# Completion signalling of the per-batch Gram matmuls, and the VectorE and ScalarE waits that consume it, in a fused hypergraph-conv, attention and STU kernel

A Trainium2 kernel in raw Bass, reviewed for correctness before it was run.

## The reference

~~~python
import numpy as np
import jax
import jax.numpy as jnp
def _softmax(x, axis=-1):
    return jax.nn.softmax(x, axis=axis)
def _gelu(x):
    return jax.nn.gelu(x, approximate=True)
def _silu(x):
    return jax.nn.silu(x)
def _sigmoid(x):
    return jax.nn.sigmoid(x)
def _layernorm(x, axis=-1, eps=1e-05):
    m = jnp.mean(x, axis=axis, keepdims=True)
    v = jnp.var(x, axis=axis, keepdims=True)
    return (x - m) / jnp.sqrt(v + eps)
def _scatter_add(tgt, idx, src, axis=0):
    return tgt.at[idx].add(src)
def _segment_sum(src, seg, n):
    return jax.ops.segment_sum(src, seg, n)
kernel_name = 'mk_conv_attn_hybrid_d2_conv_nchw128_r4_2dc75a'
def setup_inputs(seed: int=0):
    np.random.seed(seed)
    _w = jnp.asarray
    def _rec_inputs():
        import jax
        import jax.numpy as jnp
        _gk = jax.random.key(seed)
        x = -0.0005207 + 1.001 * jax.random.normal(jax.random.fold_in(_gk, 1), (4, 32, 16, 16), jnp.float32)
        return x
    x = _rec_inputs()
    def _L0_conv_setup():
        import jax, jax.numpy as jnp
        import numpy as np
        THRESHOLD = 16.0
        BN_EPS = 1e-05
        key = jax.random.key(seed)
        k_x, k_w, k_b, k_g, k_be = jax.random.split(key, 5)
        B, C, H, W = (4, 32, 16, 16)
        C2 = 32
        x = jax.random.normal(k_x, (B, C, H, W), dtype=jnp.float32)
        W_fc = jax.random.normal(k_w, (C2, C), dtype=jnp.float32) * (1.0 / np.sqrt(C))
        b_fc = jax.random.normal(k_b, (C2,), dtype=jnp.float32) * 0.01
        gamma = jnp.ones((C2,), dtype=jnp.float32) + 0.1 * jax.random.normal(k_g, (C2,), dtype=jnp.float32)
        beta = 0.1 * jax.random.normal(k_be, (C2,), dtype=jnp.float32)
        return {'x': x, 'W_fc': W_fc, 'b_fc': b_fc, 'gamma': gamma, 'beta': beta}
    _L0_conv_all = _L0_conv_setup()
    _L0_conv_in = {k: v for k, v in _L0_conv_all.items() if k in ('W_fc', 'b_fc', 'gamma', 'beta')}
    del _L0_conv_all
    def _L1_attn_setup():
        import jax, jax.numpy as jnp
        import numpy as np
        key = jax.random.key(seed)
        x = jax.random.normal(key, (4, 1024, 32), dtype=jnp.float32)
        return {'x': x}
    _L1_attn_all = _L1_attn_setup()
    _L1_attn_in = {k: v for k, v in _L1_attn_all.items() if k in ()}
    del _L1_attn_all
    def _L1_ffn_setup():
        import jax, jax.numpy as jnp
        import numpy as np
        PADDED_SL = 2048
        TEMPERATURE = 1.0
        SIGMA_POW = 0.25
        def _stu_conv(phi, u, n):
            b, sl, d = u.shape
            sgn = jnp.where(jnp.arange(sl) % 2 == 0, 1.0, -1.0).astype(u.dtype)
            sgn3 = sgn[None, :, None]
            Vf = jnp.fft.rfft(phi, n=n, axis=0)
            Uf_p = jnp.fft.rfft(u, n=n, axis=1)
            Uf_m = jnp.fft.rfft(u * sgn3, n=n, axis=1)
            U_plus = jnp.fft.irfft(Vf[None, :, :, None] * Uf_p[:, :, None, :], n=n, axis=1)[:, :sl]
            U_minus = jnp.fft.irfft(Vf[None, :, :, None] * Uf_m[:, :, None, :], n=n, axis=1)[:, :sl]
            U_minus = U_minus * sgn[None, :, None, None]
            return (U_plus, U_minus)
        def _compute_spectral(u, sigma, phi, Mpp, Mpm):
            U_plus, U_minus = _stu_conv(phi, u, PADDED_SL)
            s = sigma ** SIGMA_POW
            out = jnp.einsum('btkd,k,kde->bte', U_plus, s, Mpp)
            out = out + jnp.einsum('btkd,k,kde->bte', U_minus, s, Mpm)
            return out
        def _compute_ar_u(Mu, u):
            sl = u.shape[1]
            out = jnp.zeros(u.shape[:2] + (Mu.shape[-1],), dtype=u.dtype)
            for i in range(Mu.shape[0]):
                ui = jnp.pad(u, ((0, 0), (i, 0), (0, 0)))[:, :sl]
                out = out + jnp.einsum('btd,de->bte', ui, Mu[i])
            return out
        def _stu(u, sigma, phi, Mu, Mpp, Mpm):
            return _compute_spectral(u, sigma, phi, Mpp, Mpm) + _compute_ar_u(Mu, u)
        key = jax.random.key(seed)
        ks = jax.random.split(key, 8)
        b, sl, d, K, k_u = (2, 1024, 32, 16, 3)
        x = jax.random.normal(ks[0], (b, sl, d), dtype=jnp.float32)
        sigma = jax.random.uniform(ks[1], (K,), dtype=jnp.float32, minval=0.001, maxval=1.0)
        phi = jax.random.normal(ks[2], (sl, K), dtype=jnp.float32) / np.sqrt(sl)
        M_u = jax.random.normal(ks[3], (4, k_u, d, d), dtype=jnp.float32) * 0.02
        M_phi_plus = jax.random.normal(ks[4], (4, K, d, d), dtype=jnp.float32) * 0.02
        M_phi_minus = jax.random.normal(ks[5], (4, K, d, d), dtype=jnp.float32) * 0.02
        log_weights = jnp.ones((4,), dtype=jnp.float32)
        u01 = jax.random.uniform(ks[6], (4,), dtype=jnp.float32, minval=1e-06, maxval=1.0 - 1e-06)
        gumbel = -jnp.log(-jnp.log(u01))
        return {'x': x, 'sigma': sigma, 'phi': phi, 'M_u': M_u, 'M_phi_plus': M_phi_plus, 'M_phi_minus': M_phi_minus, 'log_weights': log_weights, 'gumbel': gumbel}
    _L1_ffn_all = _L1_ffn_setup()
    _L1_ffn_in = {k: v for k, v in _L1_ffn_all.items() if k in ('sigma', 'phi', 'M_u', 'M_phi_plus', 'M_phi_minus', 'log_weights', 'gumbel')}
    del _L1_ffn_all
    return {'x': x, 'L0_conv_W_fc': _L0_conv_in['W_fc'], 'L0_conv_b_fc': _L0_conv_in['b_fc'], 'L0_conv_gamma': _L0_conv_in['gamma'], 'L0_conv_beta': _L0_conv_in['beta'], 'L1_ffn_sigma': _L1_ffn_in['sigma'], 'L1_ffn_phi': _L1_ffn_in['phi'], 'L1_ffn_M_u': _L1_ffn_in['M_u'], 'L1_ffn_M_phi_plus': _L1_ffn_in['M_phi_plus'], 'L1_ffn_M_phi_minus': _L1_ffn_in['M_phi_minus'], 'L1_ffn_log_weights': _L1_ffn_in['log_weights'], 'L1_ffn_gumbel': _L1_ffn_in['gumbel']}
def reference(x, L0_conv_W_fc, L0_conv_b_fc, L0_conv_gamma, L0_conv_beta, L1_ffn_sigma, L1_ffn_phi, L1_ffn_M_u, L1_ffn_M_phi_plus, L1_ffn_M_phi_minus, L1_ffn_log_weights, L1_ffn_gumbel):
    import jax
    import jax.numpy as jnp
    def _L0_conv_ref(x, W_fc, b_fc, gamma, beta):
        import jax, jax.numpy as jnp
        import numpy as np
        THRESHOLD = 16.0
        BN_EPS = 1e-05
        b, c, h, w = x.shape
        xf = x.reshape(b, c, h * w).transpose(0, 2, 1)
        sq = jnp.sum(xf * xf, axis=-1)
        d2 = sq[:, :, None] + sq[:, None, :] - 2.0 * jnp.einsum('bic,bjc->bij', xf, xf)
        dist = jnp.sqrt(jnp.maximum(d2, 0.0))
        incidence = (dist < THRESHOLD).astype(x.dtype)
        xe = jnp.einsum('bnc,dc->bnd', xf, W_fc) + b_fc
        deg_e = jnp.sum(incidence, axis=1)
        edge = jnp.einsum('bve,bvc->bec', incidence, xe)
        edge = jnp.where(deg_e > 0, 1.0 / deg_e, 0.0)[:, :, None] * edge
        deg_v = jnp.sum(incidence, axis=2)
        vert = jnp.einsum('bve,bec->bvc', incidence, edge)
        vert = jnp.where(deg_v > 0, 1.0 / deg_v, 0.0)[:, :, None] * vert
        out = vert + xf
        out = out.transpose(0, 2, 1).reshape(b, -1, h, w)
        mean = jnp.mean(out, axis=(0, 2, 3))
        var = jnp.var(out, axis=(0, 2, 3))
        y = (out - mean[None, :, None, None]) * jax.lax.rsqrt(var[None, :, None, None] + BN_EPS)
        y = gamma[None, :, None, None] * y + beta[None, :, None, None]
        return y * jax.nn.sigmoid(y)
    def _L1_attn_ref(x):
        import jax, jax.numpy as jnp
        import numpy as np
        scores = jnp.einsum('bsd,btd->bst', x, x)
        attn_weights = jax.nn.softmax(scores, axis=-1)
        return jnp.einsum('bst,btd->bsd', attn_weights, x)
    def _L1_ffn_ref(x, sigma, phi, M_u, M_phi_plus, M_phi_minus, log_weights, gumbel):
        import jax, jax.numpy as jnp
        import numpy as np
        PADDED_SL = 2048
        TEMPERATURE = 1.0
        SIGMA_POW = 0.25
        def _stu_conv(phi, u, n):
            b, sl, d = u.shape
            sgn = jnp.where(jnp.arange(sl) % 2 == 0, 1.0, -1.0).astype(u.dtype)
            sgn3 = sgn[None, :, None]
            Vf = jnp.fft.rfft(phi, n=n, axis=0)
            Uf_p = jnp.fft.rfft(u, n=n, axis=1)
            Uf_m = jnp.fft.rfft(u * sgn3, n=n, axis=1)
            U_plus = jnp.fft.irfft(Vf[None, :, :, None] * Uf_p[:, :, None, :], n=n, axis=1)[:, :sl]
            U_minus = jnp.fft.irfft(Vf[None, :, :, None] * Uf_m[:, :, None, :], n=n, axis=1)[:, :sl]
            U_minus = U_minus * sgn[None, :, None, None]
            return (U_plus, U_minus)
        def _compute_spectral(u, sigma, phi, Mpp, Mpm):
            U_plus, U_minus = _stu_conv(phi, u, PADDED_SL)
            s = sigma ** SIGMA_POW
            out = jnp.einsum('btkd,k,kde->bte', U_plus, s, Mpp)
            out = out + jnp.einsum('btkd,k,kde->bte', U_minus, s, Mpm)
            return out
        def _compute_ar_u(Mu, u):
            sl = u.shape[1]
            out = jnp.zeros(u.shape[:2] + (Mu.shape[-1],), dtype=u.dtype)
            for i in range(Mu.shape[0]):
                ui = jnp.pad(u, ((0, 0), (i, 0), (0, 0)))[:, :sl]
                out = out + jnp.einsum('btd,de->bte', ui, Mu[i])
            return out
        def _stu(u, sigma, phi, Mu, Mpp, Mpm):
            return _compute_spectral(u, sigma, phi, Mpp, Mpm) + _compute_ar_u(Mu, u)
        T = x.shape[1]
        outs = []
        for i, frac in enumerate((1, 2, 4, 8)):
            xi = x[:, :T // frac]
            si = _stu(xi, sigma, phi, M_u[i], M_phi_plus[i], M_phi_minus[i])
            si = jnp.pad(si, ((0, 0), (0, T - si.shape[1]), (0, 0)))
            outs.append(si)
        y_soft = jax.nn.softmax((log_weights + gumbel) / TEMPERATURE)
        y_hard = jax.nn.one_hot(jnp.argmax(y_soft), 4, dtype=y_soft.dtype)
        weights = y_hard - jax.lax.stop_gradient(y_soft) + y_soft
        stacked = jnp.stack(outs, axis=-1)
        return jnp.sum(stacked * weights, axis=-1)
    def _gn(v, G=32, eps=1e-05):
        B_, C_, H_, W_ = v.shape
        g = v.reshape(B_, G, C_ // G, H_, W_)
        m = jnp.mean(g, axis=(2, 3, 4), keepdims=True)
        s = jnp.var(g, axis=(2, 3, 4), keepdims=True)
        return ((g - m) / jnp.sqrt(s + eps)).reshape(v.shape)
    def _ln_c(v, eps=1e-06):
        m = jnp.mean(v, axis=1, keepdims=True)
        s = jnp.var(v, axis=1, keepdims=True)
        return (v - m) / jnp.sqrt(s + eps)
    def _ln_t(v, eps=1e-05):
        m = jnp.mean(v, axis=-1, keepdims=True)
        s = jnp.var(v, axis=-1, keepdims=True)
        return (v - m) / jnp.sqrt(s + eps)
    def _to_tokens(v):
        B_, C_, H_, W_ = v.shape
        return v.reshape(B_, C_, H_ * W_).transpose(0, 2, 1)
    def _from_tokens(t, like):
        B_, C_, H_, W_ = like.shape
        return t.transpose(0, 2, 1).reshape(B_, C_, H_, W_)
    x = x + _L0_conv_ref(_gn(x), L0_conv_W_fc, L0_conv_b_fc, L0_conv_gamma, L0_conv_beta)
    t = _to_tokens(x)
    t = t + _L1_attn_ref(_ln_t(t))
    t = t + _L1_ffn_ref(_ln_t(t), L1_ffn_sigma, L1_ffn_phi, L1_ffn_M_u, L1_ffn_M_phi_plus, L1_ffn_M_phi_minus, L1_ffn_log_weights, L1_ffn_gumbel)
    x = _from_tokens(t, x)
    return x
_drawn_inputs = setup_inputs
def setup_inputs(seed=0):
    import zlib
    import numpy as np
    out = dict(_drawn_inputs(seed))
    spreads = {'L1_ffn_log_weights': (1.0, 0.2)}
    factors = {'L0_conv_W_fc': 8.0, 'L0_conv_b_fc': 8.0, 'L1_ffn_sigma': 2.881}
    for name, (base, spread) in spreads.items():
        noise = np.random.default_rng([zlib.crc32(name.encode()), seed]).standard_normal(out[name].shape)
        drawn = base * np.exp(spread * noise) if base else spread * noise
        out[name] = jnp.asarray(drawn.astype(out[name].dtype))
    for name, factor in factors.items():
        out[name] = (out[name] * factor).astype(out[name].dtype)
    return out
~~~

## The kernel before

This version failed with a data race:

~~~text
PsumBankConflict: PSUM bank conflict (core 0): DVE READ(quad) and the earlier PE WRITE(quad) both use PSUM bank 5, partitions 0-31, and nothing orders them: the earlier instruction is PE instruction #24 and engine DVE is only synchronized with PE instructions through #23. Two engines may not access one 2048-byte PSUM bank within the same 32-partition quadrant at the same time, reads included and whether or not their bytes overlap (here partitions 0-127 on PE and 0-127 on DVE): the bank is one single-ported RAM per partition and the hardware does not arbitrate. On trn2 the NEFF runs to completion and NRT reports TRAINIUM_NC_ERROR_TYPE_PSUM_COLLISION (NRT_EXEC_COMPLETED_WITH_ERR, code 1004), a colliding read can return corrupted data and a colliding Activation or DVE write is mostly dropped; measured for every pairing of a PE write, an Activation read or write and a DVE read or write in one block, clean across quadrants and across banks. Order the two with a semaphore wait, or put them on different banks. (neuron-cc's scheduler fences such pairs, in a pass concourse does not run; Tile serializes the accesses to each PSUM bank.)
Prior Instruction I-228 :  PE Matmult out=[dt.float32@quad_set+768:[[2048, 128], [1, 256]]] in=[dt.float32@h_set+8192:[[256, 32], [1, 256]], dt.float32@h_set+8320:[[256, 32], [1, 128]]] start_tensor_calc=True stop_tensor_calc=True tile_size=(32, 128) tile_position=(32, 0)  update:S[s_gram]++1
[cut]
~~~

~~~python
from contextlib import ExitStack
import numpy as np
import concourse.bass as bass
from concourse import mybir
ALU = mybir.AluOpType
ACT = mybir.ActivationFunctionType
F32 = mybir.dt.float32
F16 = mybir.dt.float16
I32 = mybir.dt.int32
AX_X = mybir.AxisListType.X
RMAX = bass.bass_isa.ReduceOp.max
B, C, T = 4, 32, 256
P = B * C
HT = T // 2
NX = 4
K = 16
NTAU = 3
PH = P // C
T4 = T // PH
NPAIR = C // 2
BN_EPS = 1e-5
GN_EPS = 1e-5
LN_EPS = 1e-5
RADIUS2 = 16.0 ** 2
USCALE = 256.0
GTOP = 2.0 ** 13
IDENT, CENTER_BD, CENTER_ALL, SAME_C, REP_K = (n * P for n in range(5))
SIGN = 5 * P
COL32 = SIGN + T
BMASK = COL32 + B
NCONST = BMASK + B * 6
P_WT, P_BIAS, P_GAMMA, P_BETA, P_SIGMA, P_LOGW, P_GUMBEL = 0, P, 2 * P, 2 * P + 1, 2 * P + 2, 2 * P + 3, 2 * P + 7
P_EXPERT = P_GUMBEL + NX
P_RANK = P_EXPERT + NX
NSMALL = P_RANK + NX
SPOTS = dict(silu=2, ln1=2, z=4, scores=4, av=4, ln2=0)
WARM_START, WARM_LN2, WARM_VAR = 8, 2, 5
def stu_hybrid_kernel(nc, x, consts, small, mfilt, phi4, mu4, out):
    with ExitStack() as ctx:
        def sb(name, shape, dt=F32):
            return ctx.enter_context(nc.sbuf_tensor(name, shape, dt))
        sems = {}
        def sem(name):
            if name not in sems:
                sems[name] = ctx.enter_context(nc.semaphore("s_" + name))
            return sems[name]
        bank = [ctx.enter_context(nc.psum_tensor(f"bank{i}", [P, 512], F32)) for i in range(4)]
        quad = ctx.enter_context(nc.psum_tensor("quad", [P, 4, 512], F32))
        chainA, chainB, gbank = bank[0], bank[1], bank[2:4]
        x_sb = sb("x_sb", [P, T])
        cst = sb("cst", [P, NCONST])
        sml = sb("sml", [P, NSMALL])
        m_sb = sb("m_sb", [P, C * C])
        phi_sb = sb("phi_sb", [P, T])
        phis = sb("phis", [P, T])
        mu_sb = sb("mu_sb", [P, NX, T])
        halfblk = sb("halfblk", [P, B, P], F16)
        hq = sb("hq", [P, 2, T], F16)
        busy = sb("busy", [P, 512], F16)
        spare = sb("spare", [P, 1])
        cover = sb("cover", [P, NX])
        maskp = sb("maskp", [P, B, T4])
        mbd = sb("mbd", [P, C, PH, C])
        eps = sb("eps", [P, 4])
        lg = sb("lg", [P, 8 * NX])
        tiny = sb("tiny", [P, 32])
        rw = sb("rw", [P, P])
        amax = sb("amax", [P, 4])
        gmax = sb("gmax", [P, 4])
        gh = sb("gh", [P, T4, PH, C], F16)
        gl = sb("gl", [P, T4, PH, C], F16)
        g01 = sb("g01", [P, T])
        st = sb("st", [P, 8])
        h = sb("h", [P, T])
        hsq = sb("hsq", [P, T])
        sqj = sb("sqj", [P, B, T])
        thr = sb("thr", [P, 2, B])
        hgraph = sb("hgraph", [P, B, 2, T])
        deg = sb("deg", [P, 2, B])
        rdeg = sb("rdeg", [P, 2, B])
        rdegb = sb("rdegb", [P, 2, B, C])
        rdegc = sb("rdegc", [P, T])
        xe = sb("xe", [P, 2, P])
        edgec = sb("edgec", [P, T])
        edget = sb("edget", [P, 2, B, C])
        conv = sb("conv", [P, T])
        bnst = sb("bnst", [P, B, 6])
        y = sb("y", [P, T])
        th = sb("th", [P, T])
        x1 = sb("x1", [P, T])
        xm = sb("xm", [P, T])
        sq = sb("sq", [P, T])
        std = sb("std", [P, 8])
        rstd = sb("rstd", [P, 8])
        rstdb = sb("rstdb", [P, 2, B, C])
        z = sb("z", [P, T])
        zt = sb("zt", [P, 2, B, C])
        e_sb = sb("e_sb", [P, B, 2, T])
        den = sb("den", [P, 2, B])
        o_sb = sb("o_sb", [P, T])
        t2 = sb("t2", [P, T])
        u32 = sb("u32", [P, T])
        u2 = sb("u2", [P, 2, B, T4], F16)
        yb = sb("yb", [P, 2, B, T4])
        res = sb("res", [P, T])
        ident = cst[:, IDENT:IDENT + P]
        logits, expl, soft, onehot, wts = (lg[:, n * NX:(n + 1) * NX] for n in range(5))
        lmax, lsum, smax, ws, sig, sc, isc, p2, wsel = (tiny[:, n:n + 1] for n in range(9))
        lrec, bnd, fmax = tiny[:, 9:10], tiny[:, 10:11], tiny[:, 11:12]
        ltmp = lg[:, 5 * NX:6 * NX]
        mean, var, gstd, grstd = (st[:, n:n + 1] for n in range(4))
        bnaff = sb("bnaff", [P, 8])
        bstd, brstd, ba, bb, ba2, bb2 = (bnaff[:, n + 2:n + 3] for n in range(6))
        rs6 = sb("rs6", [P, 6])
        cs6 = sb("cs6", [P, 6])
        block = ctx.enter_context(nc.Block())
        def spots(name):
            names = list(SPOTS)
            a = sum(SPOTS[n] for n in names[:names.index(name)])
            return range(a, a + SPOTS[name])
        assert sum(SPOTS.values()) == NPAIR
        @block.sync
        def _(sp):
            sp.dma_start(x_sb[:, :], x).then_inc(sem("x_in"), 16)
            sp.dma_start(cst[:, :], consts).then_inc(sem("const_in"), 16)
            sp.dma_start(phi_sb[:, :], phi4).then_inc(sem("phi_in"), 16)
            sp.dma_start(mu_sb[:, :, :], mu4.rearrange("p (i f) -> p i f", i=NX)).then_inc(sem("mu_in"), 16)
            sp.wait_ge(sem("res"), 1)
            sp.dma_start(out, res[:, :]).then_inc(sem("out"), 16)
            sp.wait_ge(sem("out"), 16)
        @block.gpsimd
        def _(pool):
            pool.memset(halfblk[:, :, :], 0.0).then_inc(sem("zero"), 1)
            pool.wait_ge(sem("zero"), 1)
            for b in range(B):
                pool.memset(halfblk[32 * b:32 * b + 32, b, :], 0.5).then_inc(sem("halfblk"), 1)
            pool.wait_ge(sem("halfblk"), B)
            pool.memset(mbd[:, :, :, :], 0.0).then_inc(sem("zero"), 1)
            pool.wait_ge(sem("mu_in"), 16)
            pool.wait_ge(sem("wts"), 1)
            pool.wait_ge(sem("zero"), 2)
            for i in range(NX):
                pool.tensor_scalar(mu_sb[:, i, :], mu_sb[:, i, :], wts[:, i:i + 1], 0.0, ALU.mult, ALU.add)\
                    .then_inc(sem("muw"), 1)
            for i in range(1, NX):
                pool.wait_ge(sem("muw"), NX + i - 1)
                pool.tensor_tensor(mu_sb[:, 0, :], mu_sb[:, 0, :], mu_sb[:, i, :], ALU.add).then_inc(sem("muw"), 1)
            pool.wait_ge(sem("amax"), 4)
            pool.partition_all_reduce(gmax[:, :], amax[:, :], P, RMAX).then_inc(sem("gmax"), 1)
            pool.wait_ge(sem("scale"), 1)
            pool.wait_ge(sem("gmax"), 1)
            pool.tensor_scalar(mu_sb[:, 1, :], mu_sb[:, 0, :], sc, 0.0, ALU.mult, ALU.add).then_inc(sem("ars"), 1)
            pool.wait_ge(sem("ars"), 1)
            pool.wait_ge(sem("g_low"), NPAIR)
            ghv = gh[:, 0:2, :, :].rearrange("p m r e -> p (m r e)")
            glv = gl[:, 0:2, :, :].rearrange("p m r e -> p (m r e)")
            pool.tensor_tensor(g01[:, :], ghv, glv, ALU.add).then_inc(sem("g01"), 1)
            pool.wait_ge(sem("g01"), 1)
            pool.tensor_tensor(g01[:, :], g01[:, :], mu_sb[:, 1, :], ALU.add).then_inc(sem("g01"), 1)
            pool.wait_ge(sem("g01"), 2)
            pool.tensor_scalar(ghv, g01[:, :], 1.0, 0.0, ALU.mult, ALU.add).then_inc(sem("g01"), 1)
            pool.wait_ge(sem("g01"), 3)
            pool.tensor_tensor(glv, g01[:, :], ghv, ALU.subtract).then_inc(sem("g_ready"), 1)
        @block.scalar
        def _(act):
            act.dma_start(sml[:, :], small).then_inc(sem("small_in"), 16)
            act.dma_start(m_sb[:, :], mfilt).then_inc(sem("m_in"), 16)
            def tables(func):
                act.activation(spare[:, :], eps[:, 0:1], func)
            def g_high(name):
                for q in spots(name):
                    act.wait_ge(sem("g_psum"), q + 1)
                    act.activation(gh[:, :, :, 2 * q:2 * q + 2].rearrange("p m r e -> p e (m r)"),
                                   gbank[q % 2][:, :].rearrange("p (e f) -> p e f", e=2), ACT.Copy)\
                       .then_inc(sem("g_high"), 1)
            act.wait_ge(sem("eps"), 1)
            tables(ACT.Sqrt)
            act.wait_ge(sem("gn_mv"), 1)
            act.activation(gstd, var, ACT.Sqrt, bias=eps[:, 0:1]).then_inc(sem("gn_std"), 1)
            act.wait_ge(sem("small_in"), 16)
            act.activation(sig, sml[:, P_SIGMA:P_SIGMA + 1], ACT.Sqrt).then_inc(sem("sig"), 1)
            act.wait_ge(sem("sig"), 1)
            act.activation(sig, sig, ACT.Sqrt).then_inc(sem("sig"), 1)
            act.wait_ge(sem("h"), 1)
            act.activation(hq[:, 0, :], h[:, :], ACT.Square).then_inc(sem("hsq_high"), 1)
            act.wait_ge(sem("logits"), 1)
            act.activation(expl, ltmp, ACT.Exp).then_inc(sem("expl"), 1)
            for n, bk in enumerate((chainA, chainB)):
                act.wait_ge(sem("sqj_psum"), n + 1)
                act.activation(sqj[:, 2 * n:2 * n + 2, :], bk[:, :].rearrange("p (b t) -> p b t", b=2), ACT.Copy)\
                   .then_inc(sem("sqj"), 1)
            tables(ACT.Sqrt)
            act.wait_ge(sem("rdeg"), 1)
            act.activation(rdegb[:, :, :, :], rdeg[:, :, :].unsqueeze(3).broadcast_to([P, 2, B, C]), ACT.Copy)\
               .then_inc(sem("rdegb"), 1)
            act.wait_ge(sem("edge_psum"), 1)
            act.activation(edgec[:, :], chainA[:, 0:T], ACT.Copy).then_inc(sem("edgec"), 1)
            act.wait_ge(sem("rdegc_psum"), 1)
            act.activation(rdegc[:, :], chainA[:, 0:T], ACT.Copy).then_inc(sem("rdegc"), 1)
            act.wait_ge(sem("zero"), 2)
            act.wait_ge(sem("mix_psum"), 2)
            act.wait_ge(sem("amax"), 2)
            for j in range(PH):
                act.activation(mbd[32 * j:32 * j + 32, 16:32, j, :],
                               gbank[1][32 * j:32 * j + 32, :].rearrange("p (e d) -> p e d", d=C), ACT.Copy)\
                   .then_inc(sem("mbd_a"), 1)
            act.wait_ge(sem("bn_mv"), 1)
            act.activation(bstd, bnaff[:, 1:2], ACT.Sqrt, bias=eps[:, 1:2]).then_inc(sem("bn_std"), 1)
            tables(ACT.Exp)
            act.wait_ge(sem("halves"), 1)
            act.activation(th[:, :], conv[:, :], ACT.Tanh, scale=ba2, bias=bb2).then_inc(sem("th"), 1)
            tables(ACT.Sqrt)
            g_high("silu")
            act.wait_ge(sem("xm_psum"), 1)
            act.activation(sq[:, :], quad[:, 0, 0:T], ACT.Square).then_inc(sem("sq"), 1)
            g_high("ln1")
            act.wait_ge(sem("var_psum"), 1)
            act.activation(std[:, :], chainB[:, 0:8], ACT.Sqrt, bias=eps[:, 2:3]).then_inc(sem("std"), 1)
            tables(ACT.Exp)
            g_high("z")
            act.wait_ge(sem("zt_psum"), 1)
            act.activation(zt[:, :, :, :].rearrange("p h b c -> p (h b c)"), chainB[:, 0:T], ACT.Copy)\
               .then_inc(sem("zt"), 1)
            for b in range(B):
                for n in range(2):
                    act.wait_ge(sem("scores"), 2 * b + n + 1)
                    act.activation(e_sb[:, b, n, :], quad[:, b, n * T:(n + 1) * T], ACT.Exp,
                                   accum_out=den[:, n, b:b + 1]).then_inc(sem("exp"), 1)
                if b == 1:
                    g_high("scores")
            tables(ACT.Sqrt)
            act.wait_ge(sem("av"), 1)
            act.activation(o_sb[:, :], chainA[:, 0:T], ACT.Copy).then_inc(sem("o"), 1)
            g_high("av")
            act.wait_ge(sem("xm_psum"), 2)
            act.activation(sq[:, :].rearrange("p (b t) -> p b t", b=B), quad[:, :, 0:T4], ACT.Square)\
               .then_inc(sem("sq"), 1)
            g_high("ln2")
            act.wait_ge(sem("var_psum"), 2)
            act.activation(std[:, :], chainB[:, 0:8], ACT.Sqrt, bias=eps[:, 3:4], scale=USCALE ** -2)\
               .then_inc(sem("std"), 1)
        @block.tensor
        def _(pe):
            def g_psum(name):
                for q in spots(name):
                    if q == 0:
                        pe.wait_ge(sem("phis"), 1)
                        pe.wait_ge(sem("mbd_a"), PH)
                        pe.wait_ge(sem("mbd_v"), PH)
                    if q >= 2:
                        pe.wait_ge(sem("g_low"), q - 1)
                    for n in range(2):
                        mm = pe.matmul(gbank[q % 2][:, n * T:(n + 1) * T],
                                       mbd[:, 2 * q + n, :, :].rearrange("p j d -> p (j d)"), phis[:, :],
                                       start=True, stop=True)
                    mm.then_inc(sem("g_psum"), 1)
            def keep_busy(dst, count):
                for _ in range(count):
                    pe.matmul(dst, busy[:, 0:P], busy[:, :], start=True, stop=True)
            def turn(dst, src, signal):
                for n in range(2):
                    mm = pe.transpose(dst[:, n * P:(n + 1) * P], src[:, n * P:(n + 1) * P], ident)
                mm.then_inc(sem(signal), 1)
            def gram(b, src, signal):
                r = slice(32 * b, 32 * b + 32)
                for n in range(2):
                    pe.matmul(quad[:, b, n * T:(n + 1) * T], src[r, n * HT:(n + 1) * HT], src[r, :],
                              start=True, stop=True).then_inc(sem(signal), 1)
            def mix(n):
                pe.matmul(gbank[n][:, :], rw[:, :], m_sb[:, 512 * n:512 * n + 512], start=True, stop=True)\
                  .then_inc(sem("mix_psum"), 1)
            pe.wait_ge(sem("busy"), 1)
            keep_busy(gbank[1][:, :], WARM_START)
            pe.wait_ge(sem("h"), 1)
            gram(0, h, "gram")
            pe.wait_ge(sem("hsq_high"), 1)
            pe.wait_ge(sem("hsq_low"), 1)
            pe.wait_ge(sem("halfblk"), B)
            for b in range(B):
                for part in range(2):
                    mm = pe.matmul((chainA, chainB)[b // 2][:, (b % 2) * T:(b % 2) * T + T], halfblk[:, b, :],
                                   hq[:, part, :], start=(part == 0), stop=(part == 1))
                if b % 2:
                    mm.then_inc(sem("sqj_psum"), 1)
                if b == 1:
                    for n in range(2):
                        for part in range(2):
                            mm = pe.matmul(gbank[0][:, n * B:(n + 1) * B], hq[:, part, n * HT:(n + 1) * HT],
                                           halfblk[:, :, 0], start=(part == 0), stop=(part == 1))
                    mm.then_inc(sem("sqi_psum"), 1)
            gram(1, h, "gram")
            gram(2, h, "gram")
            pe.wait_ge(sem("small_in"), 16)
            for n in range(2):
                mm = pe.matmul(gbank[1][:, n * P:(n + 1) * P], h[:, n * HT:(n + 1) * HT], sml[:, P_WT:P_WT + P],
                               start=True, stop=True)
            mm.then_inc(sem("xe_psum"), 1)
            gram(3, h, "gram")
            pe.wait_ge(sem("xe"), 1)
            pe.wait_ge(sem("sqj"), 1)
            for b in range(B):
                for n in range(2):
                    if n == 0:
                        pe.wait_ge(sem("compare"), 2 * b + 2)
                    mm = pe.matmul(chainA[32 * b:32 * b + 32, 0:T], xe[:, n, 32 * b:32 * b + 32], hgraph[:, b, n, :],
                                   start=(n == 0), stop=(n == 1))
            mm.then_inc(sem("edge_psum"), 1)
            pe.wait_ge(sem("m_in"), 16)
            pe.wait_ge(sem("rw"), 1)
            pe.wait_ge(sem("thr"), 1)
            mix(0)
            pe.wait_ge(sem("const_in"), 16)
            pe.wait_ge(sem("edgec"), 1)
            pe.wait_ge(sem("sqj"), 2)
            turn(chainB, edgec, "edget_psum")
            pe.wait_ge(sem("rdegb"), 1)
            turn(chainA, rdegb[:, :, :, :].rearrange("p h b c -> p (h b c)"), "rdegc_psum")
            mix(1)
            pe.wait_ge(sem("edget"), 1)
            for n in range(2):
                for b in range(B):
                    mm = pe.matmul(quad[32 * b:32 * b + 32, 0, 0:T], edget[:, n, b, :], hgraph[:, b, n, :],
                                   start=(n == 0), stop=(n == 1))
            mm.then_inc(sem("vert_psum"), 1)
            pe.wait_ge(sem("bnst"), 1)
            pe.matmul(chainB[:, 0:B * 6], cst[:, SAME_C:SAME_C + P], bnst[:, :, :].rearrange("p b s -> p (b s)"),
                      start=True, stop=True).then_inc(sem("bn_psum"), 1)
            g_psum("silu")
            pe.wait_ge(sem("x1"), 1)
            pe.matmul(quad[:, 0, 0:T], cst[:, CENTER_BD:CENTER_BD + P], x1[:, :], start=True, stop=True)\
              .then_inc(sem("xm_psum"), 1)
            g_psum("ln1")
            def variance(n_th):
                pe.wait_ge(sem("sq"), n_th)
                for n in range(2):
                    mm = pe.matmul(chainB[:, n * B:(n + 1) * B], sq[:, n * P:(n + 1) * P], cst[:, COL32:COL32 + B],
                                   start=True, stop=True)
                mm.then_inc(sem("var_psum"), 1)
            variance(1)
            g_psum("z")
            pe.wait_ge(sem("rstdb"), 1)
            turn(chainA, rstdb[:, :, :, :].rearrange("p h b c -> p (h b c)"), "rstdc_psum")
            pe.wait_ge(sem("z"), 1)
            gram(0, z, "scores")
            turn(chainB, z, "zt_psum")
            gram(1, z, "scores")
            g_psum("scores")
            gram(2, z, "scores")
            gram(3, z, "scores")
            pe.wait_ge(sem("zt"), 1)
            for b in range(B):
                pe.wait_ge(sem("exp"), 2 * b + 2)
                for n in range(2):
                    mm = pe.matmul(chainA[32 * b:32 * b + 32, 0:T], zt[:, n, b, :], e_sb[:, b, n, :],
                                   start=(n == 0), stop=(n == 1))
            mm.then_inc(sem("av"), 1)
            pe.wait_ge(sem("rstdb"), 2)
            turn(chainB, rstdb[:, :, :, :].rearrange("p h b c -> p (h b c)"), "rden_psum")
            g_psum("av")
            pe.wait_ge(sem("t2"), 1)
            for j in range(PH):
                for b in range(B):
                    r = slice(32 * b, 32 * b + 32)
                    mm = pe.matmul(quad[32 * j:32 * j + 32, b, 0:T4],
                                   cst[r, CENTER_ALL + 32 * j:CENTER_ALL + 32 * j + 32], t2[r, j:T:PH],
                                   start=True, stop=True)
            mm.then_inc(sem("xm_psum"), 1)
            g_psum("ln2")
            keep_busy(gbank[1][:, :], WARM_LN2)
            variance(2)
            keep_busy(gbank[1][:, :], WARM_VAR)
            pe.wait_ge(sem("rstdb"), 3)
            turn(chainA, rstdb[:, :, :, :].rearrange("p h b c -> p (h b c)"), "rstdc_psum")
            pe.wait_ge(sem("xm"), 2)
            for r in range(PH):
                pe.matmul(quad[:, r, 0:T4], ident, t2[:, r:T:PH], start=True, stop=False, skip_group_check=True)
            acc = gbank[0][:, :].rearrange("p (s b t) -> p s b t", s=2, b=B)
            steps = [*range(2, T4), 0, 1]
            pe.wait_ge(sem("g_low"), NPAIR)
            pe.wait_ge(sem("u_high"), 1)
            for m in steps:
                if m == 0:
                    pe.wait_ge(sem("g_ready"), 1)
                pe.matmul(acc[:, 0, :, m:T4], gl[:, m, :, :].rearrange("p r e -> p (r e)"), u2[:, 0, :, 0:T4 - m],
                          start=(m == steps[0]), stop=False, skip_group_check=True)
            pe.wait_ge(sem("u_low"), 1)
            for m in steps:
                mm = pe.matmul(acc[:, :, :, m:T4], gh[:, m, :, :].rearrange("p r e -> p (r e)"),
                               u2[:, :, :, 0:T4 - m], start=False, stop=(m == steps[-1]), skip_group_check=True)
            mm.then_inc(sem("stu_psum"), 1)
            pe.wait_ge(sem("stu"), 2)
            for b in range(B):
                for r in range(PH):
                    q = slice(32 * r, 32 * r + 32)
                    for part in range(2):
                        mm = pe.matmul(quad[32 * b:32 * b + 32, r, 0:T4], cst[q, IDENT + 32 * r:IDENT + 32 * r + 32],
                                       yb[q, part, b, :], start=False, stop=(part == 1), skip_group_check=True)
            mm.then_inc(sem("back"), 1)
        @block.vector
        def _(dve):
            step = [0]
            def link(ins):
                step[0] += 1
                ins.then_inc(sem("dve_step"), 1)
                dve.wait_ge(sem("dve_step"), step[0])
            def g_low(name):
                for q in spots(name):
                    dve.wait_ge(sem("g_high"), q + 1)
                    dve.tensor_tensor(gl[:, :, :, 2 * q:2 * q + 2].rearrange("p m r e -> p e (m r)"),
                                      gbank[q % 2][:, :].rearrange("p (e f) -> p e f", e=2),
                                      gh[:, :, :, 2 * q:2 * q + 2].rearrange("p m r e -> p e (m r)"),
                                      ALU.subtract).then_inc(sem("g_low"), 1)
            for n, v in enumerate((GN_EPS, BN_EPS, LN_EPS, LN_EPS * USCALE ** -2)):
                ins = dve.memset(eps[:, n:n + 1], v)
            ins.then_inc(sem("eps"), 1)
            dve.memset(busy[:, :], 1.0).then_inc(sem("busy"), 1)
            dve.wait_ge(sem("x_in"), 16)
            link(dve.bn_stats(rs6[:, :], x_sb[:, :]))
            dve.bn_aggr(st[:, 0:2], rs6[:, :]).then_inc(sem("gn_mv"), 1)
            dve.wait_ge(sem("gn_std"), 1)
            link(dve.reciprocal(grstd, gstd))
            dve.tensor_scalar(h[:, :], x_sb[:, :], mean, grstd, ALU.subtract, ALU.mult).then_inc(sem("h"), 1)
            dve.wait_ge(sem("h"), 1)
            dve.tensor_tensor(hsq[:, :], h[:, :], h[:, :], ALU.mult).then_inc(sem("hsq"), 1)
            dve.wait_ge(sem("small_in"), 16)
            link(dve.tensor_tensor(logits, sml[:, P_LOGW:P_LOGW + NX], sml[:, P_GUMBEL:P_GUMBEL + NX], ALU.add))
            link(dve.reduce_max(lmax, logits, AX_X))
            dve.tensor_scalar(ltmp, logits, lmax, None, ALU.subtract).then_inc(sem("logits"), 1)
            dve.wait_ge(sem("hsq"), 1)
            dve.wait_ge(sem("hsq_high"), 1)
            dve.tensor_tensor(hq[:, 1, :], hsq[:, :], hq[:, 0, :], ALU.subtract).then_inc(sem("hsq_low"), 1)
            dve.wait_ge(sem("expl"), 1)
            link(dve.reduce_sum(lsum, expl, AX_X))
            link(dve.reciprocal(lrec, lsum))
            link(dve.tensor_scalar(soft, expl, lrec, None, ALU.mult))
            link(dve.reduce_max(smax, soft, AX_X))
            link(dve.scalar_tensor_tensor(out=ltmp, in0=soft, scalar=smax, in1=sml[:, P_RANK:P_RANK + NX],
                                          op0=ALU.is_equal, op1=ALU.mult))
            link(dve.reduce_max(fmax, ltmp, AX_X))
            link(dve.tensor_scalar(onehot, ltmp, fmax, None, ALU.is_equal))
            dve.wait_ge(sem("sqi_psum"), 1)
            dve.tensor_scalar(thr[:, :, :].rearrange("p h b -> p (h b)"), gbank[0][:, 0:2 * B], -1.0, RADIUS2 / 2,
                              ALU.mult, ALU.add).then_inc(sem("thr"), 1)
            link(dve.tensor_tensor(wts, onehot, soft, ALU.subtract))
            dve.tensor_tensor(wts, wts, soft, ALU.add).then_inc(sem("wts"), 1)
            def weigh():
                dve.wait_ge(sem("wts"), 1)
                link(dve.tensor_tensor(ltmp, wts, sml[:, P_EXPERT:P_EXPERT + NX], ALU.mult))
                link(dve.reduce_sum(wsel, ltmp, AX_X))
                dve.wait_ge(sem("sig"), 2)
                link(dve.tensor_tensor(ws, wsel, sig, ALU.mult))
                dve.wait_ge(sem("const_in"), 16)
                dve.tensor_scalar(rw[:, :], cst[:, REP_K:REP_K + P], ws, None, ALU.mult).then_inc(sem("rw"), 1)
            dve.wait_ge(sem("thr"), 1)
            for b in range(B):
                dve.wait_ge(sem("sqj"), b // 2 + 1)
                for n in range(2):
                    dve.wait_ge(sem("gram"), 2 * b + n + 1)
                    ins = dve.scalar_tensor_tensor(out=hgraph[:, b, n, :], in0=quad[:, b, n * T:(n + 1) * T],
                                                   scalar=thr[:, n, b:b + 1], in1=sqj[:, b, :],
                                                   op0=ALU.add, op1=ALU.is_gt, accum_out=deg[:, n, b:b + 1])
                    ins.then_inc(sem("compare"), 1)
                if b == 2:
                    dve.wait_ge(sem("xe_psum"), 1)
                    dve.tensor_tensor(xe[:, :, :], gbank[1][:, 0:2 * P].rearrange("p (h f) -> p h f", h=2),
                                      sml[:, P_BIAS:P_BIAS + P].unsqueeze(1).broadcast_to([P, 2, P]), ALU.add)\
                       .then_inc(sem("xe"), 1)
            dve.wait_ge(sem("compare"), 2 * B)
            link(dve.tensor_scalar(deg[:, :, :], deg[:, :, :], 1.0, None, ALU.max))
            dve.reciprocal(rdeg[:, :, :], deg[:, :, :]).then_inc(sem("rdeg"), 1)
            weigh()
            dve.wait_ge(sem("phi_in"), 16)
            dve.tensor_reduce(amax[:, 0:1], phi_sb[:, :], AX_X, ALU.max, apply_absolute_value=True)\
               .then_inc(sem("amax"), 1)
            dve.wait_ge(sem("rdeg"), 1)
            dve.wait_ge(sem("edget_psum"), 1)
            dve.tensor_tensor(edget[:, :, :, :], chainB[:, 0:T].rearrange("p (h b c) -> p h b c", h=2, b=B),
                              rdeg[:, :, :].unsqueeze(3).broadcast_to([P, 2, B, C]), ALU.mult)\
               .then_inc(sem("edget"), 1)
            dve.wait_ge(sem("mix_psum"), 2)
            dve.tensor_reduce(amax[:, 1:2], gbank[1][:, :], AX_X, ALU.max, apply_absolute_value=True)\
               .then_inc(sem("amax"), 1)
            dve.wait_ge(sem("vert_psum"), 1)
            dve.wait_ge(sem("rdegc"), 1)
            link(dve.tensor_tensor(conv[:, :], quad[:, 0, 0:T], rdegc[:, :], ALU.mult))
            link(dve.tensor_tensor(conv[:, :], conv[:, :], h[:, :], ALU.add))
            link(dve.bn_stats(cs6[:, :], conv[:, :]))
            dve.tensor_tensor(bnst[:, :, :], cst[:, BMASK:BMASK + B * 6].rearrange("p (b s) -> p b s", b=B),
                              cs6[:, :].unsqueeze(1).broadcast_to([P, B, 6]), ALU.mult).then_inc(sem("bnst"), 1)
            dve.wait_ge(sem("bn_psum"), 1)
            dve.bn_aggr(bnaff[:, 0:2], chainB[:, 0:B * 6]).then_inc(sem("bn_mv"), 1)
            dve.wait_ge(sem("bn_std"), 1)
            link(dve.reciprocal(brstd, bstd))
            link(dve.tensor_tensor(ba, brstd, sml[:, P_GAMMA:P_GAMMA + 1], ALU.mult))
            link(dve.scalar_tensor_tensor(out=bb, in0=ba, scalar=bnaff[:, 0:1], in1=sml[:, P_BETA:P_BETA + 1],
                                          op0=ALU.mult, op1=ALU.subtract))
            dve.tensor_scalar(ba2, ba, 0.5, None, ALU.mult)
            dve.tensor_scalar(bb2, bb, -0.5, None, ALU.mult).then_inc(sem("halves"), 1)
            dve.tensor_scalar(y[:, :], conv[:, :], ba, bb, ALU.mult, ALU.subtract).then_inc(sem("y"), 1)
            dve.wait_ge(sem("y"), 1)
            dve.wait_ge(sem("th"), 1)
            link(dve.scalar_tensor_tensor(out=th[:, :], in0=th[:, :], scalar=1.0, in1=y[:, :],
                                          op0=ALU.add, op1=ALU.mult))
            dve.scalar_tensor_tensor(out=x1[:, :], in0=th[:, :], scalar=0.5, in1=x_sb[:, :],
                                     op0=ALU.mult, op1=ALU.add).then_inc(sem("x1"), 1)
            dve.tensor_reduce(amax[:, 2:3], gbank[0][:, :], AX_X, ALU.max, apply_absolute_value=True)\
               .then_inc(sem("amax"), 1)
            dve.wait_ge(sem("muw"), 2 * NX - 1)
            dve.tensor_reduce(amax[:, 3:4], mu_sb[:, 0, :], AX_X, ALU.max, apply_absolute_value=True)\
               .then_inc(sem("amax"), 1)
            dve.wait_ge(sem("zero"), 2)
            for j in range(PH):
                dve.tensor_copy(mbd[32 * j:32 * j + 32, 0:16, j, :],
                                gbank[0][32 * j:32 * j + 32, :].rearrange("p (e d) -> p e d", d=C))\
                   .then_inc(sem("mbd_v"), 1)
            dve.wait_ge(sem("gmax"), 1)
            link(dve.tensor_tensor(bnd, gmax[:, 1:2], gmax[:, 2:3], ALU.max))
            link(dve.scalar_tensor_tensor(out=bnd, in0=bnd, scalar=2.0 * K, in1=gmax[:, 0:1],
                                          op0=ALU.mult, op1=ALU.mult))
            link(dve.tensor_scalar(bnd, bnd, gmax[:, 3:4], 1e-30, ALU.add, ALU.max))
            link(dve.tensor_scalar(p2.bitcast(I32), bnd.bitcast(I32), 0x7F800000, None, ALU.bitwise_and))
            link(dve.reciprocal(sc, p2))
            link(dve.tensor_scalar(sc, sc, GTOP / 2, None, ALU.mult))
            dve.tensor_scalar(isc, p2, 2.0 / GTOP / USCALE, None, ALU.mult).then_inc(sem("scale"), 1)
            dve.scalar_tensor_tensor(out=phis[:, :], in0=phi_sb[:, :], scalar=sc, in1=cst[:, SIGN:SIGN + T],
                                     op0=ALU.mult, op1=ALU.mult).then_inc(sem("phis"), 1)
            g_low("silu")
            def spread(src, n_th):
                link(dve.reciprocal(rstd[:, :], src))
                dve.tensor_copy(rstdb[:, :, :, :],
                                rstd[:, :].rearrange("p (h b) -> p h b", h=2).unsqueeze(3).broadcast_to([P, 2, B, C]))\
                   .then_inc(sem("rstdb"), 1)
            dve.wait_ge(sem("sq"), 1)
            dve.tensor_copy(xm[:, :], quad[:, 0, 0:T]).then_inc(sem("xm"), 1)
            g_low("ln1")
            dve.wait_ge(sem("std"), 1)
            spread(std[:, :], 1)
            g_low("z")
            dve.wait_ge(sem("xm"), 1)
            dve.wait_ge(sem("rstdc_psum"), 1)
            dve.tensor_tensor(z[:, :], xm[:, :], chainA[:, 0:T], ALU.mult).then_inc(sem("z"), 1)
            link(dve.tensor_scalar(cover[:, 0:NX], onehot, isc, None, ALU.mult))
            for i in range(1, NX):
                link(dve.tensor_tensor(cover[:, i:i + 1], cover[:, i:i + 1], cover[:, i - 1:i], ALU.add))
            dve.memset(maskp[:, :, :], 1.0).then_inc(sem("mask"), 1)
            dve.wait_ge(sem("mask"), 1)
            for i in range(NX):
                lo = 0 if i == NX - 1 else T4 >> (i + 1)
                seg = maskp[:, :, lo:T4 >> i]
                dve.tensor_scalar(seg, seg, cover[:, i:i + 1], None, ALU.mult).then_inc(sem("mask"), 1)
            g_low("scores")
            dve.wait_ge(sem("exp"), 2 * B)
            spread(den[:, :, :].rearrange("p h b -> p (h b)"), 2)
            g_low("av")
            dve.wait_ge(sem("o"), 1)
            dve.wait_ge(sem("rden_psum"), 1)
            link(dve.tensor_tensor(t2[:, :], chainB[:, 0:T], o_sb[:, :], ALU.mult))
            dve.tensor_tensor(t2[:, :], t2[:, :], x1[:, :], ALU.add).then_inc(sem("t2"), 1)
            dve.wait_ge(sem("sq"), 2)
            dve.tensor_copy(xm[:, :].rearrange("p (b t) -> p b t", b=B), quad[:, :, 0:T4]).then_inc(sem("xm"), 1)
            g_low("ln2")
            dve.wait_ge(sem("std"), 2)
            spread(std[:, :], 3)
            dve.wait_ge(sem("xm"), 2)
            dve.wait_ge(sem("rstdc_psum"), 2)
            uh, ul = (u2[:, n, :, :].rearrange("p b t -> p (b t)") for n in range(2))
            dve.tensor_tensor(uh, xm[:, :], chainA[:, 0:T], ALU.mult).then_inc(sem("u_high"), 1)
            link(dve.tensor_tensor(u32[:, :], xm[:, :], chainA[:, 0:T], ALU.mult))
            dve.tensor_tensor(ul, u32[:, :], uh, ALU.subtract).then_inc(sem("u_low"), 1)
            dve.wait_ge(sem("mask"), NX + 1)
            dve.wait_ge(sem("stu_psum"), 1)
            for part in range(2):
                dve.tensor_tensor(yb[:, part, :, :],
                                  gbank[0][:, part * T:(part + 1) * T].rearrange("p (b t) -> p b t", b=B),
                                  maskp[:, :, :], ALU.mult).then_inc(sem("stu"), 1)
            dve.wait_ge(sem("back"), 1)
            dve.tensor_copy(res[:, :].rearrange("p (t r) -> p r t", r=PH), quad[:, :, 0:T4]).then_inc(sem("res"), 1)
def constants():
    p = np.arange(P)
    group, chan = p // C, p % C
    same_group = group[:, None] == group[None, :]
    same_chan = chan[:, None] == chan[None, :]
    center = same_chan - 1.0 / C
    k = p % K
    minus = (p // K) % 2
    j = p // (2 * K)
    f = np.arange(T)
    tau = f[None, :] - j[:, None]
    sign = np.where((minus[:, None] == 1) & (tau % 2 == 1), -1.0, 1.0)
    c = np.zeros((P, NCONST))
    c[:, IDENT:IDENT + P] = np.eye(P)
    c[:, CENTER_BD:CENTER_BD + P] = center * same_group
    c[:, CENTER_ALL:CENTER_ALL + P] = center
    c[:, SAME_C:SAME_C + P] = same_chan
    c[:, REP_K:REP_K + P] = (k[:, None] == k[None, :]) & (minus[:, None] == minus[None, :])
    c[:, SIGN:SIGN + T] = sign
    c[:, COL32:COL32 + B] = (group[:, None] == np.arange(B)) / C
    c[:, BMASK:BMASK + B * 6] = np.repeat(group[:, None] == np.arange(B), 6, axis=1)
    return c.astype(np.float32)
def kernel(x, L0_conv_W_fc, L0_conv_b_fc, L0_conv_gamma, L0_conv_beta, L1_ffn_sigma, L1_ffn_phi, L1_ffn_M_u,
           L1_ffn_M_phi_plus, L1_ffn_M_phi_minus, L1_ffn_log_weights, L1_ffn_gumbel):
    import concourse.bacc as bacc
    from concourse.bass_utils import run_bass_kernel_spmd
    as_np = np.asarray
    small = np.zeros((P, NSMALL), np.float32)
    for b in range(B):
        small[32 * b:32 * b + 32, P_WT + 32 * b:P_WT + 32 * b + 32] = as_np(L0_conv_W_fc).T
    small[:, P_BIAS:P_BIAS + P] = np.tile(as_np(L0_conv_b_fc), B)
    small[:, P_GAMMA] = np.tile(as_np(L0_conv_gamma), B)
    small[:, P_BETA] = np.tile(as_np(L0_conv_beta), B)
    small[:, P_SIGMA] = np.tile(as_np(L1_ffn_sigma), P // K)
    small[:, P_LOGW:P_LOGW + NX] = as_np(L1_ffn_log_weights)
    small[:, P_GUMBEL:P_GUMBEL + NX] = as_np(L1_ffn_gumbel)
    small[:, P_EXPERT:P_EXPERT + NX] = np.repeat(np.eye(NX), P // NX, axis=0)
    small[:, P_RANK:P_RANK + NX] = np.arange(NX, 0, -1)
    mfilt = np.stack([as_np(L1_ffn_M_phi_plus), as_np(L1_ffn_M_phi_minus)], 1).transpose(0, 1, 2, 4, 3).reshape(P, C * C)
    phi = as_np(L1_ffn_phi)
    phi4 = np.zeros((PH, 2, K, T), np.float32)
    for j in range(PH):
        phi4[j, :, :, j:] = phi[:T - j].T
    mu = as_np(L1_ffn_M_u)
    mu4 = np.zeros((PH, C, NX, 2 * PH, C), np.float32)
    for j in range(PH):
        for tap in range(NTAU):
            mu4[j, :, :, j + tap, :] = mu[:, tap].transpose(1, 0, 2)
    ins = {
        "in_x": np.ascontiguousarray(as_np(x)).reshape(P, T),
        "in_consts": constants(),
        "in_small": small,
        "in_mfilt": np.ascontiguousarray(mfilt),
        "in_phi4": phi4.reshape(P, T),
        "in_mu4": mu4.reshape(P, NX * T),
    }
    nc = bacc.Bacc("TRN2", target_bir_lowering=False, num_devices=1)
    aps = [nc.dram_tensor(n, a.shape, mybir.dt.from_np(a.dtype), kind="ExternalInput").ap() for n, a in ins.items()]
    out = nc.dram_tensor("out", (P, T), F32, kind="ExternalOutput").ap()
    stu_hybrid_kernel(nc, *aps, out)
    r = run_bass_kernel_spmd(nc, [ins], core_ids=[0])
    return r.results[0]["out"].reshape(B, C, 16, 16)
~~~

## The change

The kernel runs a hypergraph convolution, self-attention and a spectral filter on one core with hand-placed semaphores. Each batch's 256×256 Gram matrix is produced as two half matmuls that share one PSUM bank. This version signals once per batch, on the second half, and VectorE (threshold compare) and ScalarE (softmax exponential) wait for that signal before reading either half. No engine then reads a Gram bank while TensorE is still filling it.

~~~diff
--- before.py
+++ after.py
@@ -221,10 +221,10 @@
             act.wait_ge(sem("zt_psum"), 1)
             act.activation(zt[:, :, :, :].rearrange("p h b c -> p (h b c)"), chainB[:, 0:T], ACT.Copy)\
                .then_inc(sem("zt"), 1)
             for b in range(B):
+                act.wait_ge(sem("scores"), b + 1)
                 for n in range(2):
-                    act.wait_ge(sem("scores"), 2 * b + n + 1)
                     act.activation(e_sb[:, b, n, :], quad[:, b, n * T:(n + 1) * T], ACT.Exp,
                                    accum_out=den[:, n, b:b + 1]).then_inc(sem("exp"), 1)
                 if b == 1:
                     g_high("scores")
@@ -263,10 +263,11 @@
                 mm.then_inc(sem(signal), 1)
             def gram(b, src, signal):
                 r = slice(32 * b, 32 * b + 32)
                 for n in range(2):
-                    pe.matmul(quad[:, b, n * T:(n + 1) * T], src[r, n * HT:(n + 1) * HT], src[r, :],
-                              start=True, stop=True).then_inc(sem(signal), 1)
+                    mm = pe.matmul(quad[:, b, n * T:(n + 1) * T], src[r, n * HT:(n + 1) * HT], src[r, :],
+                                   start=True, stop=True)
+                mm.then_inc(sem(signal), 1)
             def mix(n):
                 pe.matmul(gbank[n][:, :], rw[:, :], m_sb[:, 512 * n:512 * n + 512], start=True, stop=True)\
                   .then_inc(sem("mix_psum"), 1)
             pe.wait_ge(sem("busy"), 1)
@@ -453,10 +454,10 @@
                 dve.tensor_scalar(rw[:, :], cst[:, REP_K:REP_K + P], ws, None, ALU.mult).then_inc(sem("rw"), 1)
             dve.wait_ge(sem("thr"), 1)
             for b in range(B):
                 dve.wait_ge(sem("sqj"), b // 2 + 1)
+                dve.wait_ge(sem("gram"), b + 1)
                 for n in range(2):
-                    dve.wait_ge(sem("gram"), 2 * b + n + 1)
                     ins = dve.scalar_tensor_tensor(out=hgraph[:, b, n, :], in0=quad[:, b, n * T:(n + 1) * T],
                                                    scalar=thr[:, n, b:b + 1], in1=sqj[:, b, :],
                                                    op0=ALU.add, op1=ALU.is_gt, accum_out=deg[:, n, b:b + 1])
                     ins.then_inc(sem("compare"), 1)
~~~

## The check

The check is the build for the chip, then a run in the instruction-level simulator with its race detector on. The run must end, and the outputs must be finite and agree with the reference within bounds. The ways it can end:

A. it passes
B. a data race: two accesses to the same memory (SBUF, PSUM or DRAM) that nothing orders, a PSUM bank conflict among them
C. a semaphore race: a wait that different increments can meet, or an increment or clear that is not ordered with a wait and can change what the wait sees
D. deadlock or hang: instructions wait on each other for ever, whether the build finds the cycle, the simulator stops, or the run times out
E. NaN or inf turns up in an output or on the way
F. wrong values: finite, but they differ from the reference by more than the check allows
G. a read of memory that was never written or still holds another tile's data, or an access out of bounds
H. the build refuses the kernel: no space, an operand or instruction that the hardware rules do not allow, or a check of the builder such as low-precision accumulation
I. the chip stops the program with an error

## The review, before the run

**Changed handshake, traced first.** `gram(b, ...)` writes both halves of `quad[:, b, :]`, which is bank 4+b. `mm.then_inc(sem(signal), 1)` sits on the second matmul. Matmuls complete in order, so one increment covers both halves.

- `"gram"`: calls for b = 0, 1, 2, 3 give values 1 to 4. DVE waits `b + 1` before its n loop.
- `"scores"`: calls for b = 0..3 give 1 to 4. ACT waits `b + 1`.
- No `2 * b + n + 1` wait on either semaphore remains. `compare` and `exp` still count 8, matching `2 * b + 2` and `2 * B`.

The reported conflict was a DVE read of bank 5 against the second half matmul. It is closed, and so is the same pattern in the softmax.

**Deadlock from later signals.** DVE at b=2 needs gram 3 and then `xe_psum`. PE issues gram 2, `xe`, gram 3 without waiting on DVE. In the softmax, PE issues gram 0, `zt`, gram 1 and `g_psum("scores")`. That last step needs `g_low` up to 10. Counts 9 and 10 follow ACT's `g_high("scores")`, which needs only scores 2. No cycle.

**Reuse of quad (banks 4–7).**
- `vert` follows `edget`, which follows all compares.
- The first `xm` follows `x1`, which follows the `conv` read.
- `gram(0, z)` follows `z`, hence `xm` 1 and `sq` 1.
- The second `xm` follows `t2`; all `exp` were already waited.
- The identity matmuls follow `sq` 2 and `xm` 2. ACT's square and DVE's copy are themselves ordered by `sq`.

**chainA (bank 0).** sqj → edge (`sqj` 1) → rdegc turn (`edgec`) → rstdc (through `x1`) → av (`z`) → last turn (`t2`, after `o`). All ordered.

**chainB (bank 1).** sqj → edget turn (`sqj` 2) → bn (after the edget read) → variance (`sq` 1, after `bn_aggr`) → zt (`z`, after `std`) → rden (`zt`) → variance 2 (`t2`). All ordered.

**gbank (banks 2 and 3).** In `g_psum`, q ≥ 2 waits `g_low` q−1, exactly the drain of q−2. ACT and DVE are ordered through `g_high`. `amax` 2 keeps ACT's `mbd` copies off bank 3 until DVE's reduce ends. The `keep_busy` after LN2 writes bank 3 without naming `g_low` 16. PE has already waited `t2`, which DVE issues after `g_low("av")`, so count 16 is reached.

**Accumulation bits.** The first `acc` matmul has `start=True` and clears the whole bank. The s=1 columns are then first overwritten and later added to. m=0 covers all 64 columns, so everything is written. `vert` interleaves groups only across different quadrants. Row-tiled writes in `gram`, the second `xm` and `back` give each row tile its own bank.

**Semaphores.** Each is incremented by one engine or one DMA. `muw` reaches 7, `amax` 4, `mask` 5, `mbd_a` and `mbd_v` 4 each, `g_low` 16, `rstdb` 3. All match their waits.

**GpSimd.** `ghv` and `glv` are rewritten only after `g_low` 16. PE reads m = 0 and 1 only after `g_ready`. The m ≥ 2 bytes are disjoint. Its read of `mu_sb[:, 0, :]` is ordered through `amax` 4, whose last step waited `muw` 7.

**Uninitialised reads.** `mbd` is zeroed before both partial fills. `eps`, `busy` and the loaded inputs are all waited for.

**Numerics.** Scores reach about 32, so exp is near 8e13, safe in fp32. `u` is about 256 times a unit-variance value and G stays below 2^13, both inside fp16. The high/low split drops only the low×low product. The hard mask ignores unselected weights, which are exactly 0.

**Least trusted.** ACT's repeated `tables(...)` writes to `spare`: the Exp and Sqrt calls around `th` have no completion wait between them. They are in-order writes of one engine and nothing reads the result, so a report is unlikely. The second doubt is that code after the old failure point has no shown run.

A 88%, B 5%, C 1%, D 1%, E 0.5%, F 3%, G 0.5%, H 0.5%, I 0.5%

Forecast: A.

## The result

The version failed with a data race.

~~~text
RaceCondition: Single-core race (core 0)
WRITE(spare) without proper synchronization with prior op WRITE(spare) which is Activation instruction #20, but this WRITE is only synchronized with Activation instructions through #19.
Prior Instruction I-132 : ACT Activation out=[dt.float32@spare_set:[[1, 128], [1, 1]]] in=[dt.float32@eps_set:[[4, 128], [1, 1]], 0, 1, 0] func=ActivationFunctionType.Exp 
Current Instruction I-135 : ACT Activation out=[dt.float32@spare_set:[[1, 128], [1, 1]]] in=[dt.float32@eps_set:[[4, 128], [1, 1]], 0, 1, 0] func=ActivationFunctionType.Sqrt 
~~~

## The repair

A later version passed the same check. Against the failing version:

~~~diff
--- before.py
+++ after.py
@@ -57,7 +57,7 @@
         halfblk = sb("halfblk", [P, B, P], F16)
         hq = sb("hq", [P, 2, T], F16)
         busy = sb("busy", [P, 512], F16)
-        spare = sb("spare", [P, 1])
+        spare = sb("spare", [P, 8])
         cover = sb("cover", [P, NX])
         maskp = sb("maskp", [P, B, T4])
         mbd = sb("mbd", [P, C, PH, C])
@@ -165,8 +165,10 @@
         def _(act):
             act.dma_start(sml[:, :], small).then_inc(sem("small_in"), 16)
             act.dma_start(m_sb[:, :], mfilt).then_inc(sem("m_in"), 16)
+            loads = []
             def tables(func):
-                act.activation(spare[:, :], eps[:, 0:1], func)
+                loads.append(func)
+                act.activation(spare[:, len(loads) - 1:len(loads)], eps[:, 0:1], func)
             def g_high(name):
                 for q in spots(name):
                     act.wait_ge(sem("g_psum"), q + 1)
~~~

## Which parts matter

Each of these was run through the same check:

- only the part of the repair at lines 60 to 60 (from `spare = sb("spare", [P, 1])`) of the failing version: was refused by the build ("AssertionError: activation free size mismatch: AP[0] has 8 elements per partition, AP[1] has 1 elements per partition /   line 638, in kernel: stu_hybrid_kernel(nc, *aps, out) /   line 164, in stu_hybrid_kernel: @block.scalar")
- only the part of the repair at lines 168 to 169 (from `def tables(func):`) of the failing version: was refused by the build ("IndexError: slice (Some(1), Some(2), None) for dimension 1 is out of range [0, 1] for [128, 1] /   line 640, in kernel: stu_hybrid_kernel(nc, *aps, out) /   line 164, in stu_hybrid_kernel: @block.scalar")

## Why

**The fault.** `tables(func)` loads an activation table by running a dummy activation, `act.activation(spare[:, :], eps[:, 0:1], func)`. Every call writes the same `[P, 1]` buffer, and no call increments a semaphore. The ScalarE program makes six calls, in this order: Sqrt, Sqrt, Exp, Sqrt, Exp, Sqrt. The tool names an Exp write followed by a Sqrt write. That fits the third and fourth calls, on either side of the tanh.

The order around them on ScalarE is:

1. The `bstd` activation increments `bn_std`.
2. `tables(ACT.Exp)` writes `spare`.
3. `act.wait_ge(sem("halves"), 1)`.
4. The tanh writes `th` and increments `th`.
5. `tables(ACT.Sqrt)` writes `spare` again.

The wait on `halves` proves only that `bstd` finished. VectorE waits for `bn_std`, computes, then increments `halves`, so the chain starts before the Exp write. The tanh's increment comes after the Exp write, but ScalarE waits on nothing downstream of it before step 5.

Counting the two `dma_start` calls and then each activation makes `bstd` number 19 and the Exp call number 20. This matches "prior op WRITE(spare) which is Activation instruction #20 ... only synchronized with Activation instructions through #19".

**Why the other pairs are not reported.** By the code, each has a round trip through another engine that begins after the earlier call.

- First to second: `gstd` → `gn_std` → `h`, and ScalarE waits for `h`.
- Second to third: `edgec` → the PE turn → `rdegc_psum`, which ScalarE waits for.
- Fourth to fifth: `g_high` q=0 → `g_low` 1 → `g_psum` 3, waited for in `g_high("ln1")`.
- Fifth to sixth: `g_high` q=4 → `g_low` 5 → `g_psum` 7, waited for in `g_high("z")`.

Only the pair around the tanh lacks such a trip.

**Relation to the change.** The Gram edit did not touch this code; both calls were already there. The old failure struck in the Gram stage, on which the tanh depends, so the earlier run stopped before this point. The new run got past the Gram compares, which is consistent with the handshake being right.

**The repair.** `spare` grows to `[P, 8]`, and each call takes its own column, `spare[:, len(loads) - 1:len(loads)]`. Six calls use columns 0 to 5, each written once, so no two writes share bytes.

Both parts are needed. Widening alone was refused, because `spare[:, :]` then has 8 elements per partition against one in `eps[:, 0:1]`. Indexing alone was refused when the second call sliced column 1 of a one-column buffer. The `loads` list serves only to number the calls.

The repair adds no ordering. It removes the overlap, which is a real cure for a write-after-write on a buffer whose contents nobody wants.

A wait on `th` before step 5 would also put a completion after the Exp write into ScalarE's view. That alternative was not run.

**Not settled.** The message gives no source line, so the tie to the third and fourth calls rests on the function order and the instruction count.

## On a chip

No harm to the output is visible in the code: nothing reads `spare`, so whichever dummy write lands last changes no result. Whether the two writes could really land out of order on a chip is not shown; the Trainium skill's page "PSUM — Partial Sum Buffer" says only that the ScalarE queue is strict FIFO. On the evidence here, only the checker objects.

## The review in hindsight

The review found the exact place and then dismissed it. It wrote that the Exp and Sqrt calls around `th` "have no completion wait between them", and went on: "They are in-order writes of one engine and nothing reads the result, so a report is unlikely." Two things were assumed there: that issue order on one engine satisfies the detector, and that a write without a reader is exempt. It gave B 5% and forecast A.

The kernel's own text argued against the first assumption. ScalarE waits on its own semaphore, `act.wait_ge(sem("sig"), 1)`, between the two square roots of `sig`. VectorE's `link` does the same after many instructions. The Trainium skill's page "VectorE: DVE Perf Modes" also reports stale same-engine reads without a semaphore, so program order is not completion.

The round trips that order the other four adjacent pairs of calls could have been traced as carefully as the banks were; that would have singled out this pair as the only one without one. The Gram counts and the bank tracing have no flaw that the later runs expose.

## What to carry to other kernels

When a helper on ScalarE, VectorE or GpSimd writes one scratch buffer at every call, list its calls and find, for each adjacent pair, an explicit drain of the engine between the two, or a wait by the engine, before the later call, that descends from the completion of one of its own compute instructions at or after the earlier call. In-order issue on one engine did not satisfy the race detector, even for two writes that nobody reads. If the contents do not matter, give each call its own address and change the buffer and the index together. After repairing the first report of a check that stops there, trace the unchanged code beyond that point with equal strictness.
